# A change to a kernel

A Trainium2 kernel in Tile. Each change is traced through the code before it is run; then its result is given, and at the end why.

## The inputs

From the reference program:

~~~python
kernel_name = 'mk_xattn_ffn_d1_seqx_r4_f78b94'
~~~

The reference program's inputs, by name, type and shape:

~~~text
x: float32 [4, 512, 256]
ctx_1024: float32 [4, 1024, 256]
mask_BxS2_ik0: int32 [4, 1024]
L0_xattn_w_q: float32 [256, 256]
L0_xattn_w_k: float32 [256, 256]
L0_xattn_w_v: float32 [256, 256]
L0_xattn_w_o: float32 [256, 256]
L0_ffn_ln1_weight: float32 [256]
L0_ffn_ln1_bias: float32 [256]
L0_ffn_ln2_weight: float32 [256]
L0_ffn_ln2_bias: float32 [256]
L0_ffn_qkv_weight: float32 [384, 256]
L0_ffn_proj_weight: float32 [256, 256]
L0_ffn_router_weight: float32 [8, 256]
L0_ffn_moe_w1: float32 [8, 256, 512]
L0_ffn_moe_w2: float32 [8, 512, 256]
~~~

## The kernel

This version passes the check below. Parts that the changes do not touch are left out, as marked.

~~~python
from contextlib import ExitStack
import concourse.bass as bass
import concourse.tile as tile
from concourse import mybir
from concourse._compat import with_exitstack
F32 = mybir.dt.float32
I32 = mybir.dt.int32
AF = mybir.ActivationFunctionType
ALU = mybir.AluOpType
AX = mybir.AxisListType
PSUM = bass.MemoryType.PSUM
ENGINE = mybir.EngineType
P = 128
B, S, SK, D = 4, 512, 1024, 256
H, DK, KVH, REP = 16, 16, 4, 4
E, F = 8, 512
NQT = S // P
NKC = SK // P
NC = H // 4
KC = D // P
M = B * NC
EPS = 1e-5
SCALE = 0.25
MASKED = -40000.0
AHEAD = 10
PAIRED = 8 * M - AHEAD
VRING = 12
KRING = 3
# ... lines 29 to 37 stand in the diff
C_ID = C_FOLD + P
C_DEN = C_ID + P
C_SPREAD = C_DEN + NC * H
C_KROWS = C_SPREAD + NC * P
C_QROW = C_KROWS + P
C_MAXROW = C_QROW + P
C_RANK = C_MAXROW + P
C_END = C_RANK + E
class Plan:
# ... lines 47 to 49 left out
    def add(
        self, cost, first, last, f, *args, behind=None, lag=1, also=None, vector=0, slack=0
    ):
        waits = [(n, l) for n, l in ((behind, lag), (also, 1)) if n is not None]
        self.pieces.append([cost, first, last, f, args, waits, None, vector, slack])
        return len(self.pieces) - 1
    def chain(self, first, last, pieces, behind=None, other=()):
        slack = last - first - sum(p[1] for p in pieces)
        at = first
        chain = []
        for n, (cost, lag, vector, f, args) in enumerate(pieces):
            at += lag
            behind = self.add(
                cost,
                at,
                at + max(slack * (n + 1) // len(pieces), 0),
                f,
                *args,
# ... lines 68 to 72 left out
            chain.append(behind)
        return chain
    def spread(self, start, end):
        steps = {T: [] for T in range(start, end)}
        left = sorted(range(len(self.pieces)), key=lambda n: (self.pieces[n][2], n))
        for T in range(start, end):
            rate, total = 0.0, 0.0
            for n in left:
# ... lines 81 to 83 left out
            for n in list(left):
                cost, first, last, f, args, waits, _, vector, _ = self.pieces[n]
                done = [(self.pieces[k][6], lag) for k, lag in waits]
                if first > T or not all(d is not None and d + lag <= T for d, lag in done):
                    continue
                if last > T and cost and taken and taken + cost / 2 > rate:
                    continue
                if last > T and vector and taken_vector + vector > self.VECTOR:
                    continue
                self.pieces[n][6] = T
                left.remove(n)
                taken += cost
                taken_vector += vector
        assert not left, [self.pieces[n] for n in left]
        self.level(start, end)
        for n in sorted(range(len(self.pieces)), key=lambda n: (self.pieces[n][2], n)):
            steps[self.pieces[n][6]].append(tuple(self.pieces[n][3:5]))
        return steps
    @staticmethod
    def length(T, cost, vector):
        if T < 0:
            return 0.1 * (cost + vector)
        own, vectors = (3.3, 2.5) if T < PAIRED else (2.2, 0.0)
        tensor = max(own + cost, 4.0 + 0.2 * cost if T < PAIRED else 0.0)
        late = max(vectors + vector - tensor, 0.0)
        return tensor + 0.7 * late + 0.1 * cost**2 + 0.05 * vector**2
    def level(self, start, end):
        cost, vector = dict.fromkeys(range(start, end), 0.0), dict.fromkeys(range(start, end), 0.0)
        follow = {n: [] for n in range(len(self.pieces))}
        for n, piece in enumerate(self.pieces):
            cost[piece[6]] += piece[0]
            vector[piece[6]] += piece[7]
# ... lines 116 to 121 left out
        while moved:
            moved = False
            for n, piece in enumerate(self.pieces):
                at = piece[6]
# ... lines 126 to 158 left out
):
    nc = tc.nc
    keep = ctx.enter_context(tc.tile_pool(name="keep", bufs=1))
    k2 = ctx.enter_context(tc.tile_pool(name="k2", bufs=2))
    k3 = ctx.enter_context(tc.tile_pool(name="k3", bufs=3))
    psw = ctx.enter_context(tc.tile_pool(name="psw", bufs=4, space=PSUM))
    pss = ctx.enter_context(tc.tile_pool(name="pss", bufs=3, space=PSUM))
    pso = ctx.enter_context(tc.tile_pool(name="pso", bufs=1, space=PSUM))
# ... lines 167 to 173 left out
    xt = keep.tile([P, B, NQT, D], F32, name="xt")
# ... lines 175 to 177 left out
    router_sb = keep.tile([P, KC, E], F32, name="router_sb")
    ln_sb = keep.tile([P, 4, KC], F32, name="ln_sb")
    power = keep.tile([P, 1], F32, name="power")
    shared = keep.tile([P, SHARED], F32, name="shared")
    given = [0]
    def part(n, size):
        at = [given[0] + size * i for i in range(n)]
        given[0] += n * size
        return [shared[:, a : a + size] for a in at]
# ... lines 187 to 192 left out
    [qaug_even] = part(1, NQT * SLOT)
# ... lines 194 to 198 left out
    [rows_a] = part(1, FIRST * ROW)
    qaug_odd = rows_a[:, 0 : NQT * SLOT]
    ks_ring = xTe_ring = part(2, D)
    q1_ring = h_ring = part(2, S)
# ... lines 203 to 206 left out
    def turn(ring):
        n = turns[id(ring)] = turns.get(id(ring), -1) + 1
        return ring[n % len(ring)]
    nc.gpsimd.memset(power, -0.5)
    def power_of(v, n, tag, name):
        r = k2.tile([P, n], F32, tag=f"r{tag}", name=f"r{name}")
        nc.gpsimd.tensor_tensor(r, v, power.to_broadcast([P, n]), ALU.pow)
        return r
    def newton(v, r, n, tag, name):
        s = k2.tile([P, n], F32, tag=f"s{tag}", name=f"s{name}")
        nc.vector.scalar_tensor_tensor(s, v, -0.5, r, ALU.mult, ALU.mult)
        nc.vector.tensor_tensor(s, s, r, ALU.mult)
        nc.vector.scalar_tensor_tensor(r, s, 1.5, r, ALU.add, ALU.mult)
    def statistics(src, n, tag, name):
        st = k2.tile([P, n, 6], F32, tag=f"st{tag}", name=f"st{name}")
        mv = k2.tile([P, n, 2], F32, tag=f"mv{tag}", name=f"mv{name}")
        for i in range(n):
            nc.vector.bn_stats(st[:, i, :], src(i))
            nc.vector.bn_aggr(mv[:, i, :], st[:, i, :])
        return mv
    def transposed(dst, src, name, weight=None):
        ps = bank(name)
        for c in range(KC):
            for i in range(2):
                n = 2 * c + i
                nc.tensor.transpose(
                    ps[:, n * P : (n + 1) * P], src(i)[:, c * P : (c + 1) * P], ident
                )
        if weight is None:
            nc.scalar.copy(dst.rearrange("p c m -> p (c m)"), ps)
        else:
            for c in range(KC):
                nc.scalar.activation(
                    dst[:, c, :],
# ... lines 241 to 243 left out
                    scale=ln_sb[:, weight, c : c + 1],
                )
    def wide(name, tag="wide", bufs=2):
        return k2.tile([P, KC, 2 * P], F32, tag=tag, name=name, bufs=bufs)
    def numbers(name, pattern, base, per_partition=0):
        n = 1
        for _, count in pattern:
            n *= count
        i = k2.tile([P, 64], I32, tag="numbers", name=f"{name}_i", bufs=1)
        nc.gpsimd.iota(i[:, 0:n], pattern=pattern, base=base, channel_multiplier=per_partition)
        f = keep.tile([P, n], F32, name=name)
# ... lines 255 to 267 stand in the diff
        nc.gpsimd.affine_select(
            before, ones, pattern=[[1, P]], compare_op=ALU.is_gt, fill=0.0, base=0, channel_multiplier=-1
        )
# ... lines 271 to 277 stand in the diff
        nc.vector.tensor_tensor(
            earlier,
            rank.unsqueeze(1).to_broadcast([P, E, E]),
            rank.unsqueeze(2).to_broadcast([P, E, E]),
            ALU.is_gt,
        )
    def fill(e):
        filled.append(
            nc.sync.dma_start(
                out=table[e * TOKENS : (e + 1) * TOKENS, :].rearrange("(k p) w -> p k w", p=P),
                in_=named["zeros"].unsqueeze(1).to_broadcast([P, TOKENS // P, ROW]),
            )
        )
    def after(inst, others):
        for o in others:
            tc.add_manual_dep(
                inst.ins,
                o.ins.name,
                mybir.DependencyInfo(mybir.DependencyClass.Sync, mybir.DependencyReason.DATA),
                reason="rows of a table",
            )
    keys, values = {}, {}
    HALF = 2 * H
    def norms_of(b, h):
        n = f"n{b}_{h}"
        mv = statistics(lambda i: xt[:, b, 2 * h + i, :], 2, "n", n)
        v = k2.tile([P, 2, 2], F32, tag="vn", name=f"v{n}")
        nc.vector.tensor_scalar(v[:, 0, :], mv[:, :, 1], EPS, None, ALU.add)
        nc.vector.reciprocal(v[:, 1, :], v[:, 0, :])
        nc.vector.tensor_tensor(v[:, 1, :], v[:, 1, :], mv[:, :, 1], ALU.mult)
        nc.vector.tensor_scalar(v[:, 1, :], v[:, 1, :], EPS, None, ALU.add)
        flat = v.rearrange("p a t -> p (a t)")
        return mv, flat, power_of(flat, 4, "n", n)
    def norms_end(b, h, mv, flat, r):
        n = f"{b}_{h}"
        newton(flat, r, 4, "n", f"n{n}")
        both = k2.tile([P, 2], F32, tag="both", name=f"both{n}")
        back = k2.tile([P, 2], F32, tag="back", name=f"back{n}")
        minus = k2.tile([P, 2], F32, tag="minus2", name=f"minus2{n}")
        nc.vector.tensor_tensor(both, r[:, 0:2], r[:, 2:4], ALU.mult)
        nc.vector.tensor_tensor(back, flat[:, 2:4], r[:, 2:4], ALU.mult)
        nc.vector.scalar_tensor_tensor(minus, mv[:, :, 0], -1.0, both, ALU.mult, ALU.mult)
        return both, back, minus
    late = {}
    def products_of(name, b):
        if b < B - 1:
            return k2.tile([P, B - 1, HALF, DK], F32, tag="pr", name=name, bufs=1)
        return late["pool"].tile([P, B, HALF, DK], F32, tag="prlast", name=name, bufs=2)
    def half(b, h):
        n = f"{b}_{h}"
        last = b == B - 1
        mv, *rest = norms_of(b, h)
        yield "D1.7 G1.1"
        both, back, minus = norms_end(b, h, mv, *rest)
        t0 = 2 * h
        if last:
            yield "D1.1!"
        hn = k2.tile([P, 2, D], F32, tag="hn", name=f"hn{n}")
        for i in range(2):
            src = xt[:, b, t0 + i, :]
            of = slice(i, i + 1)
            if last:
                nc.scalar.activation(
                    hn[:, i, :], src, AF.Identity, bias=minus[:, of], scale=both[:, of]
                )
            else:
                nc.vector.tensor_scalar(
                    hn[:, i, :], src, mv[:, i, 0:1], both[:, of], ALU.subtract, ALU.mult
                )
        yield "A1.2!"
        hT = wide(f"hT{n}")
        transposed(hT, lambda i: hn[:, i, :], f"psh{n}", 0)
        yield "P0.5 A1.1!"
        if h == 0:
            keys[b] = keep.tile([P, NQT, KVH * DK], F32, tag=f"keys{b}", name=f"keys{b}")
            values[b] = keep.tile([P, NQT, KVH * DK], F32, tag=f"values{b}", name=f"values{b}")
        q = k2.tile([P, 2, D], F32, tag="q", name=f"q{n}", bufs=1)
        for i in range(2):
# ... lines 356 to 365 left out
            copy = nc.scalar.copy if last else nc.vector.tensor_copy
# ... lines 367 to 378 left out
        if b == 0:
            yield
            yield
            yield
            at = k2.tile([P, HALF, DK], F32, tag="at", name=f"at{n}", bufs=1)
            nc.gpsimd.tensor_copy(grouped(at), of_batch(values, 0))
            yield
        else:
            def engine(j):
                return nc.vector if b >= 2 and j % 2 else nc.gpsimd
            pr = products_of(f"pr{n}", b)
            for j in range(b + 1):
                engine(j).tensor_tensor(
# ... lines 392 to 394 left out
                    ALU.mult,
                )
            yield "D1.5|G2.4"
            sc = k2.tile([P, B, HALF], F32, tag="sc", name=f"sc{n}")[:, 0 : b + 1, :]
            top = k2.tile([P, HALF], F32, tag="top", name=f"top{n}")
            by_head = sc.rearrange("p j n -> p n j")
            over = [P, b + 1, HALF]
            nc.vector.tensor_reduce(sc, pr[:, 0 : b + 1], AX.X, ALU.add)
            nc.vector.tensor_reduce(top, by_head, AX.X, ALU.max)
            nc.vector.tensor_tensor(sc, sc, top.unsqueeze(1).to_broadcast(over), ALU.subtract)
            if last:
                yield "D3!"
            nc.scalar.activation(sc, sc, AF.Exp, scale=SCALE)
            yield "A2.9"
            nc.vector.tensor_reduce(top, by_head, AX.X, ALU.add)
            nc.vector.reciprocal(top, top)
            nc.vector.tensor_tensor(sc, sc, top.unsqueeze(1).to_broadcast(over), ALU.mult)
            yield "D1"
            at = k2.tile([P, HALF, DK], F32, tag="at", name=f"at{n}", bufs=1)
            pr = products_of(f"pv{n}", b)
            for j in range(b + 1):
                engine(j).tensor_tensor(
                    grouped(pr[:, j] if j or last else at),
# ... lines 418 to 420 left out
                    .unsqueeze(3)
                    .to_broadcast([P, 2 * KVH, REP, DK]),
                    ALU.mult,
                )
            if last:
                yield "D1.5|G2.4"
                nc.vector.tensor_reduce(
                    at.rearrange("p n d -> p (n d)"),
                    pr.rearrange("p j n d -> p (n d) j"),
                    AX.X,
                    ALU.add,
                )
            for j in range(1, 1 if last else b + 1):
                (nc.vector if b == 2 else nc.gpsimd).tensor_tensor(at, at, pr[:, j], ALU.add)
            yield "D2.2!"
        aT = wide(f"aT{n}")
        rows_of = at.rearrange("p (i h) d -> p i (h d)", i=2)
        transposed(aT, lambda i: rows_of[:, i, :], f"psa{n}")
        yield "P0.5 A0.6!"
        h2 = k2.tile([P, 2, D], F32, tag="h2", name=f"h2{n}", bufs=1)
        for i in range(2):
            ps = bank(f"psp{n}_{i}")
# ... lines 443 to 449 left out
                )
            nc.vector.scalar_tensor_tensor(
                h2[:, i, :], hn[:, i, :], back[:, i : i + 1], ps[:, 0:D], ALU.mult, ALU.add
            )
            yield "P0.9 D0.5"
        mv2 = statistics(lambda i: h2[:, i, :], 2, "m", f"m{n}")
        v = k2.tile([P, 2], F32, tag="vm", name=f"vm{n}")
# ... lines 457 to 466 stand in the diff
        for i in range(2):
            nc.vector.tensor_scalar(
                rows[:, i, 0:D], h2[:, i, :], mv2[:, i, 0:1], r[:, i : i + 1], ALU.subtract, ALU.mult
            )
        yield "D1.4!"
        xT = wide(f"xT{n}")
        transposed(xT, lambda i: rows[:, i, :], f"psx{n}", 2)
        yield "P0.5 A1.1!"
# ... lines 475 to 484 left out
        small = [P, 2, E]
        lg = k2.tile(small, F32, tag="lg", name=f"lg{n}")
        m = k2.tile([P, 2, 1], F32, tag="m", name=f"m{n}")
        lgs = ps[:, 0 : 2 * E].rearrange("p (i e) -> p i e", e=E)
        nc.vector.tensor_reduce(m, lgs, AX.X, ALU.max)
        nc.vector.tensor_tensor(lg, lgs, m.to_broadcast(small), ALU.subtract)
        if last:
            yield "P1 D0.4!"
        nc.scalar.activation(lg, lg, AF.Exp)
        yield "A2.8"
        nc.vector.tensor_reduce(m, lg, AX.X, ALU.add)
        nc.vector.reciprocal(m, m)
        nc.vector.tensor_tensor(lg, lg, m.to_broadcast(small), ALU.mult)
        cand = k2.tile(small, F32, tag="cand", name=f"cand{n}")
# ... lines 499 to 520 stand in the diff
        nc.tensor.matmul(ps[:, E : 2 * E], before, chosen[:, 1, :], start=True, stop=False)
        nc.tensor.matmul(ps[:, E : 2 * E], ones, chosen[:, 0, :], start=False, stop=True)
        for i in range(2):
            nc.tensor.matmul(
                ps[:, 2 * E : 3 * E], ones, chosen[:, i, :], start=(i == 0), stop=(i == 1)
            )
        place = k2.tile(small, F32, tag="place", name=f"place{n}")
        nc.vector.tensor_tensor(
            place,
            ps[:, 0 : 2 * E].rearrange("p (i e) -> p i e", e=E),
            base.unsqueeze(1).to_broadcast(small),
            ALU.add,
        )
        nc.vector.tensor_tensor(base, ps[:, 2 * E : 3 * E], base, ALU.add)
        nc.vector.tensor_tensor(
            picks, picks, place.unsqueeze(1).to_broadcast([P, 2, 2, E]), ALU.mult
        )
        pos = k2.tile([P, 2, 2], F32, tag="pos", name=f"pos{n}")
# ... lines 539 to 563 stand in the diff
            out=table,
            out_offset=bass.IndirectOffsetOnAxis(ap=index, axis=0),
            in_=rows,
            in_offset=None,
            bounds_check=E * TOKENS - 1,
            oob_is_err=False,
        )
# ... lines 571 to 617 stand in the diff
            ge,
            n.unsqueeze(2).to_broadcast(over),
# ... lines 620 to 635 stand in the diff
            incl.unsqueeze(1).to_broadcast(over),
# ... lines 637 to 680 stand in the diff
            n = at0 + i
            row = nc.sync.value_load(at[0:1, 0, n : n + 1], min_val=0, max_val=E * TOKENS - P)
            inst = nc.sync.dma_start(out=rows[:, i, :], in_=table[bass.ds(row, P), :])
# ... lines 684 to 699 stand in the diff
            nc.sync.dma_start(
                out=w_sb[:, e * n : (e + 1) * n].rearrange("p (c f) -> p c f", f=width),
                in_=source[e].rearrange("(c p) f -> p c f", p=P),
            )
    tc_order = tc.manual_schedule(engines=ORDERED)
    ctx.enter_context(tc_order)
    on, onT, oraw = {}, {}, {}
    def divide(m):
        b, g = divmod(m, NC)
        if g == 0:
            on[b] = keep.tile([P, NQT, D], F32, tag="on", name=f"on{b}")
        ps = bank(f"psd{m}")
        for t in range(NQT):
# ... lines 713 to 715 left out
        o = ps.rearrange("p (t j d) -> p t j d", t=NQT, d=2 * DK)
        rec = k2.tile([P, NQT, 4], F32, tag="rec", name=f"rec{m}")
        nc.vector.reciprocal(rec, o[:, :, :, DK])
        nc.vector.tensor_tensor(
            on[b][:, :, 4 * g * DK : 4 * (g + 1) * DK].rearrange("p t (j d) -> p t j d", d=DK),
            o[:, :, :, 0:DK],
            rec.unsqueeze(3).to_broadcast([P, NQT, 4, DK]),
            ALU.mult,
        )
    def transpose_o(b, h):
        onT[b, h] = wide(f"onT{b}_{h}", "onT", 1)
        transposed(onT[b, h], lambda i: on[b][:, 2 * h + i, :], f"pso{b}_{h}")
    def project_o(b, t):
        h, i = divmod(t, 2)
        ps = bank(f"psp{b}_{t}")
# ... lines 731 to 738 left out
        nc.vector.tensor_tensor(xt[:, b, t, :], ps[:, 0:D], xt[:, b, t, :], ALU.add)
    halves = {(b, h): half(b, h) for b in range(B) for h in range(2)}
    with ExitStack() as actx:
        a1 = actx.enter_context(tc.tile_pool(name="a1", bufs=1))
        a2 = actx.enter_context(tc.tile_pool(name="a2", bufs=2))
        wk_sb, wq_sb, wv_sb = (w.rearrange("p (c m) -> p c m", c=KC) for w in w_ring)
        mask_sb = xn_all[0 : B * NKC, 0:P].bitcast(I32)
# ... lines 746 to 764 left out
        nc.sync.dma_start(out=xt[:, 0], in_=x[0].rearrange("(t p) d -> p t d", p=P))
# ... lines 766 to 769 left out
        for b in range(1, B):
            nc.sync.dma_start(out=xt[:, b], in_=x[b].rearrange("(t p) d -> p t d", p=P))
# ... lines 772 to 809 left out
        def rotate(engine, dst, src, f):
            a = turn(ra_ring).rearrange("p (h d) -> p h d", d=DK)
            r = turn(rb_ring).rearrange("p (h d) -> p h d", d=DK)
            def over(x):
# ... lines 814 to 837 left out
        def project_k(b, kc):
# ... lines 839 to 852 left out
            spot = spots[kc] if b == 0 else kaug[n % KRING]
# ... lines 854 to 858 left out
        def transpose_k(b, kc):
            ps = bank(f"pskt{b}_{kc}")
            spot = spots[kc] if b == 0 else kaug[(b * NKC + kc) % KRING]
# ... lines 862 to 943 left out
        def maximum(m, c, j):
# ... lines 945 to 948 left out
            rows = slice(32 * j, 32 * j + 32)
# ... lines 950 to 963 left out
        def numerators(m, kc, j, own=True):
            b, g = divmod(m, NC)
            rows = slice(32 * j, 32 * j + 32)
# ... lines 967 to 998 left out
        START, END = -AHEAD, 8 * M + 1
# ... lines 1000 to 1006 left out
        for b in range(B):
            first = 32 * b - 32
            if b:
                turned, projected = [], []
                for kc in range(NKC):
                    p = plan.add(
                        0.86,
                        first + (6 if kc > 3 else 1),
                        first + 4 + 11 * kc // 5,
# ... lines 1016 to 1022 left out
                    projected.append(p)
                    turned.append(
                        plan.add(
                            0.45,
                            first,
                            first + 6 + 11 * kc // 5,
# ... lines 1029 to 1037 left out
                for h in range(2):
                    p = plan.add(0, first + 1, first + 3 + 3 * h, statistics_x, b, h, vector=1.4)
                    p = plan.add(
                        0,
                        first + 4,
                        first + 10 + 3 * h,
# ... lines 1044 to 1051 left out
                    x = p = plan.add(
                        0.45, first, first + 12 + 3 * h, transpose_x, b, h, behind=p, lag=2, also=q
                    )
                    for t in (2 * h, 2 * h + 1):
                        q = p = queries[b] = plan.add(
                            0.86, first, first + 13 + 3 * h + t % 2, project_q, b, t, behind=p
                        )
            v = None
            for kc in range(NKC):
                start = 32 * b - 10 + kc if kc >= 4 else kc if b == 1 else 32 * b - 34 + kc
                start = max(start, START + 1)
                last = min(32 * b + kc - 2, 8 * M - 31)
                v = p = plan.add(0.86, start, last, project_v, b, kc, behind=v, lag=0)
                k = projected[kc] if b else None
                if kc == 3 and b + 1 < B:
                    plan.add(0, start, 32 * b + 2, load_ctx, b + 1, 1, behind=p, lag=0, also=k)
                if kc == 7 and b + 2 < B:
                    plan.add(0, start, 32 * b + 6, load_ctx, b + 2, 0, behind=p, lag=0, also=k)
            if b == B - 1:
                continue
            p = divided[b * NC + NC - 1]
            for h in range(2):
                q = plan.add(0.45, 32 * b + 34, 32 * b + 36 + h, transpose_o, b, h, behind=p)
                for t in (2 * h, 2 * h + 1):
                    p = plan.add(
                        0.86, 32 * b + 35, 32 * b + 38 + h, project_o, b, t, behind=q, vector=0.4
# ... lines 1078 to 1084 stand in the diff
                last = start + (28, 34, 0)[b] if b < 2 else END - 2 + h
                chain = plan.chain(start, last, parts, behind=p, other=chain)
                p = None
            if b == 1:
                lists_due = chain[-1]
        for m in range(M):
            if m:
                plan.add(
# ... lines 1093 to 1098 left out
                    behind=queries.get(m // NC),
# ... lines 1100 to 1104 left out
        for e in range(E):
            plan.add(0, 2 + 5 * e, 2 + 5 * e, fill, e)
        first_list = plan_list(keep, FIRST, "a", False)
# ... lines 1108 to 1110 left out
        p = plan.add(0, 8 * M - 8, END - 2, load_list, "a", FIRST, rows_a, behind=p)
# ... lines 1112 to 1146 left out
        for T, work in enumerate(
            (
                ((project_k, 0, 6),),
                ((transpose_k, 0, 4), (project_k, 0, 7)),
                ((transpose_k, 0, 5),),
                ((transpose_k, 0, 6), (transpose_k, 0, 7), (others_memory,)),
            ),
            START,
        ):
            steps[T][0:0] = [(f, args) for f, *args in work]
        for T in range(START, END):
# ... lines 1158 to 1160 left out
            if m >= M:
                for j in range(4):
                    if n < M:
                        numerators(n, kc, j, own=j < 2)
# ... lines 1165 to 1172 left out
                        maximum(m, c, 2 * i + 1)
                    if n >= 0:
                        numerators(n, kc, 2 * i + 1 - half_)
                if half_ == 0 and T >= 1:
                    products(*divmod(T - 1, 8))
            if m < M and c == 7:
                maxima_done(m)
            for f, args in steps.get(T, ()):
# ... lines 1181 to 1186 stand in the diff
        ps = bank(f"psxe{k}")
        for c in range(KC):
            nc.tensor.transpose(ps[:, c * P : (c + 1) * P], x[:, c * P : (c + 1) * P], ident)
        xT_of[k] = turn(xTe_ring).rearrange("p (c m) -> p c m", c=KC)
        for c in range(KC):
            nc.scalar.activation(
                xT_of[k][:, c, :],
                ps[:, c * P : (c + 1) * P],
                AF.Identity,
                bias=ln_sb[:, 3, c : c + 1],
                scale=ln_sb[:, 2, c : c + 1],
            )
    def expert_up(k, c):
        if c == 0:
            weights_of[k] = nc.tensor.value_load(tiles[k][3], min_val=0, max_val=(E - 1) * KC * F)
            ps_of[k] = pss.tile([P, F], F32, tag="s", name=f"psu{k}")
        nc.tensor.matmul(
            ps_of[k],
# ... lines 1205 to 1209 left out
        if c == KC - 1:
            h_of[k] = turn(h_ring)
            nc.scalar.activation(h_of[k], ps_of[k], AF.Gelu_apprx_tanh)
    def expert_h(k):
# ... lines 1214 to 1216 left out
        nc.scalar.copy(h_of[k], ps)
    def expert_down(k, c):
        if c == 0:
            ps_of[k] = pso.tile([P, 512], F32, tag="av", name=f"psy{k}")[:, 0:D]
        for f in range(2 * c, 2 * c + 2):
            nc.tensor.matmul(
                ps_of[k],
                h_of[k][:, f * P : (f + 1) * P],
                w2_sb[:, bass.ds(weights_of[k] + f * D, D)],
                start=(f == 0),
                stop=(f == F // P - 1),
            )
        if c == 0:
# ... lines 1230 to 1251 stand in the diff
        for h in range(2):
            transpose_o(B - 1, h)
            yield "P0.5 A0.6!"
            for t in (2 * h, 2 * h + 1):
                project_o(B - 1, t)
            yield "P1.7 D0.5!"
            begin(halves[B - 1, h], "c")
    def last_list():
        yield from plan_list(epool, LISTS[2], "c", True)
        load_list("c", FIRST, rows_a)
        rest = LISTS[2] - FIRST
        load_list("d", rest, epool.tile([P, rest * ROW], F32, name="rows_d"))
    clock = dict.fromkeys("PADG", 0.0)
    HOP, EARLY = 0.15, 2.5
    going = {}
    def passed(work):
        at = clock["P"]
        for together in work.rstrip("!").split():
            ends = []
            for item in together.split("|"):
                clock[item[0]] = max(clock[item[0]], at) + float(item[1:])
                ends.append(clock[item[0]])
            at = max(ends) + HOP
        return at if work.endswith("!") else at - EARLY
    def begin(work, name=None):
        going[work] = clock["P"], name
    def others():
        for work in list(going):
            while work in going and going[work][0] <= clock["P"]:
                name = going[work][1]
                done = next(work, None)
                if done is None:
                    del going[work]
                    if name == "c" and not any(n == "c" for _, n in going.values()):
                        begin(last_list())
                else:
# ... lines 1288 to 1294 stand in the diff
        (0, expert_x, (), "P0.3 A1"),
    )
    begin(third())
    begin(second())
    others()
    n = 0
    while going or n < len(tiles) + 3:
        if n < len(tiles) or not going:
            for behind, piece, args, work in PIECES:
                k = n - behind
                if not 0 <= k < len(tiles):
                    continue
                piece(k, *args)
                passed(work)
                name, i = tiles[k][0:2]
# ... lines 1310 to 1320 stand in the diff
    inv_freq = (1.0 / 10000.0 ** (np.arange(0, DK, 2, dtype=np.float32) / np.float32(DK))).astype(np.float32)
    angles = np.arange(SK, dtype=np.float32)[:, None] * inv_freq[None, :]
    cos, sin = np.cos(angles).T, np.sin(angles).T
    c[:, C_ID : C_ID + P] = np.eye(P, dtype=np.float32)
    c[:, C_RANK : C_RANK + E] = np.arange(E, 0, -1)
    for j in range(4):
        for d in range(DK):
# ... lines 1328 to 1346 left out
def _laid_out(inputs):
    import numpy as np
    a = {k: np.asarray(v) for k, v in inputs.items()}
    wo = np.zeros((NC, 4, 2 * DK, D), np.float32)
# ... lines 1351 to 1370 left out
def kernel(**inputs):
    import concourse.bacc as bacc
    import numpy as np
    from concourse.bass_utils import run_bass_kernel_spmd
    nc = bacc.Bacc("TRN2", target_bir_lowering=False, num_devices=1)
    arrays, args = {}, []
    for name, a in _laid_out(inputs).items():
        a = np.ascontiguousarray(a)
        arrays[f"in_{name}_dram"] = a
        args.append(
            nc.dram_tensor(
# ... lines 1382 to 1384 left out
    args.append(nc.dram_tensor("out_0_dram", (B, S, D), F32, kind="ExternalOutput").ap())
    with tile.TileContext(nc) as tc:
        kernel_body(tc, *args)
    r = run_bass_kernel_spmd(nc, [arrays], core_ids=[0])
    return r.results[0]["out_0_dram"]
~~~

## The check

Each version is built for the chip and then run in the instruction-level simulator with its race detector on. The run must end, and the outputs must be finite and agree with the reference within bounds. A version can fail by a data race, a semaphore race, a deadlock, NaN or inf, wrong values, a read of memory that it has not written, or a refusal by the build. The simulator fills memory that was never written with NaN and refuses most reads of bytes that still belong to an earlier tile. Tile gives a tile its slot at its first write; tiles of one tag take their slots in the order in which the code first writes them, while other ready work may be reordered; a deadlock over slots is found when the kernel is built.

## Change 1, to the kernel above

~~~diff
--- before.py
+++ after.py
@@ -29,9 +29,9 @@
 ROW = D + E + 1
 TOKENS = B * S
 FAR = 1.0e6
-FIRST, SECOND = 9, 17
+FIRST, SECOND, TILES, EARLY_ALL = 9, 17, 39, 14
 SHARED = 2 * E * KC * F + FIRST * ROW + 2 * D + 2 * S + 3 * D
-LISTS = (FIRST, SECOND - FIRST, 39 - SECOND)
+LISTS = (FIRST, SECOND - FIRST, TILES - SECOND)
 ORDERED = {ENGINE.PE, ENGINE.Activation, ENGINE.DVE, ENGINE.Pool, ENGINE.SP}
 C_ROPE = 0
 C_FOLD = C_ROPE + SK
@@ -255,13 +255,15 @@
         nc.gpsimd.tensor_copy(f, i[:, 0:n])
         return f
     table = tc.dram_tile([E * TOKENS, ROW], F32, name="table")
-    filled, scattered, padded = [], [], []
+    given_rows = tc.dram_tile([2 * TOKENS, D], F32, name="given_rows")
+    filled, scattered, returned = [], [], []
+    gate = keep.tile([P, B, NQT, 2], F32, name="gate")
     named = {}
     def prepare():
-        token = named["token"] = numbers("token", [[P, B * NQT]], 0, 1)
+        named["token"] = numbers("token", [[P, B * NQT]], TOKENS, 1)
         zeros = named["zeros"] = keep.tile([P, ROW], F32, name="zeros")
         nc.gpsimd.memset(zeros, 0.0)
-        nc.gpsimd.tensor_copy(zeros[:, ROW - 1 : ROW], token[:, 0:1])
+        nc.gpsimd.memset(zeros[:, ROW - 1 : ROW], FAR)
         ones = named["ones"] = keep.tile([P, P], F32, name="ones")
         nc.gpsimd.memset(ones, 1.0)
         before = named["before"] = keep.tile([P, P], F32, name="before")
@@ -271,7 +273,6 @@
         base0 = named["base0"] = numbers("base0", [[TOKENS, E]], 0)
         named["count"] = numbers("count", [[1, max(LISTS)]], 0)
         named["full"] = numbers("full", [[P, TOKENS // P]], P)
-        named["pad0"] = numbers("pad0", [[-P, 2], [TOKENS, E]], P - 1, -1)
         base = named["base"] = keep.tile([P, E], F32, name="base")
         nc.gpsimd.tensor_copy(base, base0)
         earlier = named["earlier"] = keep.tile([P, E, E], F32, name="earlier")
@@ -457,10 +458,6 @@
         nc.vector.tensor_scalar(v, mv2[:, :, 1], EPS, None, ALU.add)
         r = power_of(v, 2, "m", f"m{n}")
         nc.gpsimd.tensor_tensor(xt[:, b, t0 : t0 + 2, :], xt[:, b, t0 : t0 + 2, :], h2, ALU.add)
-        nc.sync.dma_start(
-            out=out[b].rearrange("(t p) d -> p t d", p=P)[:, t0 : t0 + 2, :],
-            in_=xt[:, b, t0 : t0 + 2, :],
-        )
         yield "D1.4 G0.7"
         newton(v, r, 2, "m", f"m{n}")
         rows = k2.tile([P, 2, ROW], F32, tag="rows", name=f"rows{n}")
@@ -499,22 +496,23 @@
         left = k2.tile(small, F32, tag="left", name=f"left{n}")
         ranks = rank.unsqueeze(1).to_broadcast(small)
         picks = k2.tile([P, 2, 2, E], F32, tag="picks", name=f"picks{n}")
-        def largest(dst, src):
-            nc.vector.tensor_reduce(m, src, AX.X, ALU.max)
-            nc.vector.tensor_tensor(cand, src, m.to_broadcast(small), ALU.is_equal)
+        def largest(dst, src, k):
+            g = gate[:, b, t0 : t0 + 2, k : k + 1]
+            nc.vector.tensor_reduce(gate[:, b, t0 : t0 + 2, k], src, AX.X, ALU.max)
+            nc.vector.tensor_tensor(cand, src, g.to_broadcast(small), ALU.is_equal)
             nc.vector.tensor_tensor(cand, cand, ranks, ALU.mult)
             nc.vector.tensor_reduce(m, cand, AX.X, ALU.max)
             nc.vector.tensor_tensor(dst, cand, m.to_broadcast(small), ALU.is_equal)
-        largest(picks[:, 0], lg)
+        largest(picks[:, 0], lg, 0)
         yield "D1.7"
         nc.vector.scalar_tensor_tensor(left, picks[:, 0], -2.0, lg, ALU.mult, ALU.add)
-        largest(picks[:, 1], left)
+        largest(picks[:, 1], left, 1)
         chosen = k2.tile(small, F32, tag="chosen", name=f"chosen{n}")
         nc.vector.tensor_tensor(chosen, picks[:, 0], picks[:, 1], ALU.add)
-        nc.vector.tensor_tensor(rows[:, :, D : D + E], lg, chosen, ALU.mult)
+        nc.gpsimd.tensor_copy(rows[:, :, D : D + E], picks[:, 0])
         token = named["token"]
         nc.gpsimd.tensor_copy(rows[:, :, D + E], token[:, NQT * b + t0 : NQT * b + t0 + 2])
-        yield "D1.6 G0.2!"
+        yield "D1.5 G0.4!"
         base, before, ones = named["base"], named["before"], named["ones"]
         ps = bank(f"psr{n}")
         nc.tensor.matmul(ps[:, 0:E], before, chosen[:, 0, :], start=True, stop=True)
@@ -539,25 +537,12 @@
         nc.vector.tensor_reduce(pos, picks, AX.X, ALU.add)
         index = k2.tile([P, 2, 2], I32, tag="index", name=f"index{n}")
         nc.vector.tensor_copy(index, pos)
-        if b == 0 and h == 0:
-            index_of_pads = pads(chosen, place)
         yield "P1.1 D1"
-        if b == 0 and h == 0:
-            for i in range(2):
-                source = products_of(f"padrows{i}", 0)[:, 0].rearrange("p n d -> p (n d)")[:, 0:ROW]
-                nc.gpsimd.memset(source, 0.0)
-                nc.gpsimd.tensor_copy(source[:, ROW - 1 : ROW], token[:, i : i + 1])
-                for e in range(E):
-                    scatter(index_of_pads[:, i, e : e + 1], source, padded, "pads")
-                    if len(padded) == 1:
-                        after(padded[0], filled)
-                    if e % 4 == 3:
-                        yield
         for i in range(2):
             for k in range(2):
                 scatter(index[:, k, i : i + 1], rows[:, i, :], scattered, "rows")
                 if len(scattered) == 1:
-                    after(scattered[0], padded + filled)
+                    after(scattered[0], filled)
             yield "G2.6"
     def scatter(index, rows, group, name):
         inst = nc.gpsimd.indirect_dma_start(
@@ -571,47 +556,16 @@
         tc.declare_no_dep(inst.ins, group=name, reason="each writes rows of its own")
         tc.add_to_no_dep_group(name, inst.ins)
         group.append(inst)
-    def pads(chosen, place):
-        small = [P, 2, E]
-        spot = k2.tile(small, F32, tag="spot", name="spot", bufs=1)
-        big = k2.tile(small, F32, tag="big", name="big", bufs=1)
-        first = k2.tile(small, F32, tag="first", name="first", bufs=1)
-        flat = named["base0"].unsqueeze(1).to_broadcast(small)
-        pad0 = named["pad0"].rearrange("p (i e) -> p i e", e=E)
-        nc.vector.tensor_tensor(first, place, flat, ALU.subtract)
-        nc.vector.tensor_tensor(first, first, pad0, ALU.add)
-        nc.vector.tensor_tensor(spot, first, flat, ALU.is_lt)
-        nc.vector.tensor_tensor(big, spot, chosen, ALU.add)
-        nc.vector.scalar_tensor_tensor(first, big, FAR, first, ALU.mult, ALU.add)
-        index = k2.tile(small, I32, tag="pads", name="pads", bufs=1)
-        nc.vector.tensor_copy(index, first)
-        return index
     PARTS = [
         (0, 1, 1.7), (0, 2, 1.9), (0.45, 1, 0), (1.3, 1, 0.4), (1.3, 1, 0.4), (0, 1, 0), (0, 2, 1.8),
         (0, 1, 0.8), (0, 1, 0), (0.45, 2, 0), (0.86, 1, 0.5), (0.86, 1, 0.5), (0, 1, 1.4),
         (0, 2, 1.3), (0.45, 1, 0), (0.9, 1, 0.4), (0, 1, 1.7), (0, 1, 1.6), (1.1, 1, 1), (0, 1, 0),
         (0, 1, 0),
     ]
-    PADS = [(0, 1, 0), (0, 2, 0), (0, 2, 0), (0, 2, 0)]
-    def cumulated(pool, counts, name):
-        pairs = pool.tile([P, E, E], F32, tag="pairs", name=f"pairs{name}")
-        nc.vector.tensor_tensor(
-            pairs, named["earlier"], counts.unsqueeze(1).to_broadcast([P, E, E]), ALU.mult
-        )
-        excl = pool.tile([P, E], F32, tag="excl", name=f"excl{name}")
-        incl = pool.tile([P, E], F32, tag="incl", name=f"incl{name}")
-        nc.vector.tensor_reduce(excl, pairs, AX.X, ALU.add)
-        nc.vector.tensor_tensor(incl, excl, counts, ALU.add)
-        return excl, incl
     done = keep.tile([P, E], F32, name="done")
     nc.vector.memset(done, 0.0)
     planned = {}
-    def plan_list(pool, T, name, last):
-        base, base0, count = named["base"], named["base0"], named["count"]
-        n = pool.tile([P, E], F32, tag=f"ln{name}", name=f"ln{name}")
-        nc.vector.tensor_tensor(n, base, base0, ALU.subtract)
-        if last:
-            nc.vector.tensor_scalar(n, n, float(P - 1), None, ALU.add)
+    def in_tiles(dst, n, name):
         ge = k2.tile([P, E, TOKENS // P], F32, tag="sc", name=f"ge{name}")
         over = [P, E, TOKENS // P]
         nc.vector.tensor_tensor(
@@ -620,16 +574,39 @@
             named["full"].unsqueeze(1).to_broadcast(over),
             ALU.is_ge,
         )
-        nc.vector.tensor_reduce(n, ge, AX.X, ALU.add)
-        nc.vector.tensor_tensor(n, n, done, ALU.subtract)
-        excl, incl = cumulated(pool, n, name)
-        yield "D1.7"
+        nc.vector.tensor_reduce(dst, ge, AX.X, ALU.add)
+    def rows_so_far(pool, more, name):
+        n = pool.tile([P, E], F32, tag=f"ln{name}", name=f"ln{name}")
+        nc.vector.scalar_tensor_tensor(
+            n, named["base"], more, named["base0"], ALU.add, ALU.subtract
+        )
+        return n
+    def plan_list(pool, T, name, last):
+        base0, count, G = named["base0"], named["count"], 2 * E if last else E
+        n = pool.tile([P, G], F32, tag=f"lh{name}", name=f"lh{name}")
+        if last:
+            start = late["start"]
+            in_tiles(n[:, E:], rows_so_far(pool, P - 1.0, name), name)
+            nc.vector.tensor_tensor(n[:, E:], n[:, E:], start[:, E:], ALU.subtract)
+            nc.vector.tensor_tensor(n[:, 0:E], start[:, E:], start[:, 0:E], ALU.subtract)
+            earlier = late["earlier"]
+        else:
+            start, earlier = done, named["earlier"]
+            in_tiles(n, rows_so_far(pool, 0.0, name), name)
+            nc.vector.tensor_tensor(n, n, done, ALU.subtract)
+        pairs = pool.tile([P, G, G], F32, tag=f"pairs{G}", name=f"pairs{name}")
+        nc.vector.tensor_tensor(pairs, earlier, n.unsqueeze(1).to_broadcast([P, G, G]), ALU.mult)
+        excl = pool.tile([P, G], F32, tag=f"excl{G}", name=f"excl{name}")
+        incl = pool.tile([P, G], F32, tag=f"incl{G}", name=f"incl{name}")
+        nc.vector.tensor_reduce(excl, pairs, AX.X, ALU.add)
+        nc.vector.tensor_tensor(incl, excl, n, ALU.add)
+        yield "D2.2"
         end = pool.tile([P, 1], F32, tag=f"lend{name}", name=f"lend{name}")
-        nc.vector.tensor_scalar(end, incl[:, E - 1 : E], -1.0, None, ALU.add)
+        nc.vector.tensor_scalar(end, incl[:, G - 1 : G], -1.0, None, ALU.add)
         which = pool.tile([P, T], F32, tag=f"which{T}", name=f"which{name}")
         nc.vector.tensor_scalar(which, count[:, 0:T], end, None, ALU.min)
-        past = pool.tile([P, T, E + 1], F32, tag=f"past{T}", name=f"past{name}")
-        over = [P, T, E]
+        past = pool.tile([P, T, G + 1], F32, tag=f"past{T}", name=f"past{name}")
+        over = [P, T, G]
         nc.vector.memset(past[:, :, 0:1], 1.0)
         nc.vector.tensor_tensor(
             past[:, :, 1:],
@@ -637,44 +614,59 @@
             which.unsqueeze(2).to_broadcast(over),
             ALU.is_le,
         )
-        hot = pool.tile([P, T, E], F32, tag=f"hot{T}", name=f"hot{name}")
-        nc.vector.tensor_tensor(hot, past[:, :, 0:E], past[:, :, 1:], ALU.subtract)
-        v = pool.tile([P, E], F32, tag=f"lv{name}", name=f"lv{name}")
-        nc.vector.tensor_tensor(v, done, excl, ALU.subtract)
-        nc.vector.scalar_tensor_tensor(v, v, float(P), base0, ALU.mult, ALU.add)
+        hot = pool.tile([P, T, G], F32, tag=f"hot{T}", name=f"hot{name}")
+        nc.vector.tensor_tensor(hot, past[:, :, 0:G], past[:, :, 1:], ALU.subtract)
+        v = pool.tile([P, G // E, E], F32, tag=f"lv{name}", name=f"lv{name}")
+        flat = v.rearrange("p s e -> p (s e)")
+        nc.vector.tensor_tensor(flat, start, excl, ALU.subtract)
+        nc.vector.scalar_tensor_tensor(
+            v,
+            v,
+            float(P),
+            base0.unsqueeze(1).to_broadcast([P, G // E, E]),
+            ALU.mult,
+            ALU.add,
+        )
         if not last:
             step = pool.tile([P, E], F32, tag=f"lstep{name}", name=f"lstep{name}")
             nc.vector.tensor_scalar(step, excl, -1.0, float(T), ALU.mult, ALU.add)
             nc.vector.tensor_scalar(step, step, 0.0, None, ALU.max)
             nc.vector.tensor_tensor(step, step, n, ALU.min)
             nc.vector.tensor_tensor(done, done, step, ALU.add)
-        yield "D2.2"
+        yield "D2.4"
         sums = pool.tile([P, 2, T], F32, tag=f"sums{T}", name=f"sums{name}")
-        temp = pool.tile([P, T, E], F32, tag=f"temp{T}", name=f"temp{name}")
-        nc.vector.tensor_tensor(temp, hot, v.unsqueeze(1).to_broadcast(over), ALU.mult)
+        temp = pool.tile([P, T, G], F32, tag=f"temp{T}", name=f"temp{name}")
+        nc.vector.tensor_tensor(temp, hot, flat.unsqueeze(1).to_broadcast(over), ALU.mult)
         nc.vector.tensor_reduce(sums[:, 0, :], temp, AX.X, ALU.add)
         nc.vector.scalar_tensor_tensor(
             sums[:, 0, :], which, float(P), sums[:, 0, :], ALU.mult, ALU.add
         )
         nc.vector.tensor_reduce(sums[:, 1, :], past[:, :, 1:], AX.X, ALU.add)
+        if last:
+            nc.vector.scalar_tensor_tensor(
+                sums[:, 1, :], past[:, :, E], -float(E), sums[:, 1, :], ALU.mult, ALU.add
+            )
         nc.vector.tensor_scalar(sums[:, 1, :], sums[:, 1, :], float(KC * F), None, ALU.mult)
         at = pool.tile([P, 2, T], I32, tag=f"list{T}", name=f"list{name}")
         nc.vector.tensor_copy(at, sums)
+        beyond = None
         if last:
-            valid = pool.tile([P, T], F32, tag="valid", name=f"valid{name}")
-            nc.vector.tensor_scalar(valid, count[:, 0:T], end, None, ALU.is_le)
-            nc.vector.tensor_tensor(hot, hot, valid.unsqueeze(2).to_broadcast(over), ALU.mult)
-        planned[name] = hot, at
-        yield "D1.8"
-    tiles, lists, gate, number = [], {}, {}, {}
+            beyond = pool.tile([P, T], F32, tag="beyond", name=f"beyond{name}")
+            nc.vector.tensor_scalar(
+                beyond, count[:, 0:T], end, FAR, ALU.is_gt, ALU.mult
+            )
+            nc.vector.tensor_tensor(hot[:, :, 0:E], hot[:, :, 0:E], hot[:, :, E:], ALU.add)
+        planned[name] = hot[:, :, 0:E], at, beyond
+        yield "D2"
+    tiles, lists, number = [], {}, {}
     def memory_of(name, what, shape, kind):
         return (keep if name == "a" else late["pool"]).tile(
             shape, kind, tag=f"{what}{name}", name=f"{what}{name}"
         )
     def load_list(name, T, memory):
-        hot, at = planned["c" if name == "d" else name]
+        hot, at, beyond = planned["c" if name == "d" else name]
         at0 = FIRST if name == "d" else 0
-        hot = hot[:, at0 : at0 + T, :]
+        of = slice(at0, at0 + T)
         rows = memory.rearrange("p (t w) -> p t w", w=ROW)
         first, end = {"a": (0, 16), "b": (16, 24), "c": (24, 32), "d": (0, 0)}[name]
         for i in range(T):
@@ -684,16 +676,22 @@
             if i == 0:
                 after(inst, scattered[first:end])
             tiles.append((name, i, rows[:, i, :], at[0:1, 1, n : n + 1]))
-        gate[name] = memory_of(name, "gate", [P, T, 1], F32)
         number[name] = memory_of(name, "number", [P, T, 1], I32)
-        lists[name] = rows, hot
+        lists[name] = rows, hot[:, of, :], None if beyond is None else beyond[:, of]
     def gates(name, i0, i1):
-        rows, hot = lists[name]
+        rows, hot, beyond = lists[name]
         of = slice(i0, i1)
-        g8 = k2.tile([P, 9, E], F32, tag="g8", name=f"g8{name}{i0}", bufs=1)[:, 0 : i1 - i0, :]
+        T = i1 - i0
+        g8 = k2.tile([P, LISTS[2] - FIRST, E], F32, tag="g8", name=f"g8{name}{i0}", bufs=1)[:, 0:T, :]
+        to = k2.tile([P, LISTS[2] - FIRST], F32, tag="to", name=f"to{name}{i0}", bufs=1)[:, 0:T]
         nc.vector.tensor_tensor(g8, rows[:, of, D : D + E], hot[:, of, :], ALU.mult)
-        nc.vector.tensor_reduce(gate[name][:, of, 0], g8, AX.X, ALU.add)
-        nc.vector.tensor_copy(number[name][:, of, 0], rows[:, of, D + E])
+        nc.vector.tensor_reduce(to, g8, AX.X, ALU.add)
+        nc.vector.scalar_tensor_tensor(
+            to, to, -float(TOKENS), rows[:, of, D + E], ALU.mult, ALU.add
+        )
+        if beyond is not None:
+            nc.vector.tensor_tensor(to, to, beyond[:, of], ALU.add)
+        nc.vector.tensor_copy(number[name][:, of, 0], to)
     def load_weights(e):
         n = KC * F
         for w_sb, source, width in ((w1_sb, moe_w1, F), (w2_sb, moe_w2, D)):
@@ -1078,7 +1076,7 @@
                     )
             for h in range(2):
                 start = 32 * b + (40 if b < 2 else 38) + 4 * h
-                parts = PARTS[:-2] + PADS + PARTS[-2:] if b + h == 0 else PARTS
+                parts = PARTS
                 if b == 2:
                     parts = parts[: -1 - 5 * h]
                 parts = [(cost, lag, vector, next, (halves[b, h], None)) for cost, lag, vector in parts]
@@ -1181,6 +1179,18 @@
                 f(*args)
     epool = ctx.enter_context(tc.tile_pool(name="experts", bufs=1))
     late["pool"] = epool
+    earlier = late["earlier"] = epool.tile([P, 2 * E, 2 * E], F32, name="earlier2")
+    nc.gpsimd.memset(earlier, 1.0)
+    nc.gpsimd.affine_select(
+        earlier,
+        earlier,
+        pattern=[[1, 2 * E], [-1, 2 * E]],
+        compare_op=ALU.is_gt,
+        fill=0.0,
+        base=0,
+        channel_multiplier=0,
+    )
+    start = late["start"] = epool.tile([P, 2 * E], F32, name="start")
     xT_of, weights_of, h_of, ps_of = {}, {}, {}, {}
     def expert_x(k):
         x = tiles[k][2]
@@ -1230,22 +1240,51 @@
             return
         name, i, _, _ = tiles[k]
         y = turn(y_ring)
-        nc.scalar.activation(y, ps_of[k], AF.Copy, scale=gate[name][:, i, :])
-        nc.gpsimd.indirect_dma_start(
-            out=out.rearrange("b s d -> (b s) d"),
+        nc.scalar.copy(y, ps_of[k])
+        inst = nc.gpsimd.indirect_dma_start(
+            out=given_rows,
             out_offset=bass.IndirectOffsetOnAxis(ap=number[name][:, i, :], axis=0),
             in_=y,
             in_offset=None,
-            bounds_check=TOKENS - 1,
-            oob_is_err=True,
-            compute_op=ALU.add,
-        )
-    ENDS = {"a": (FIRST,), "b": (LISTS[1],), "c": (2, FIRST), "d": (5, LISTS[2] - FIRST)}
+            bounds_check=2 * TOKENS - 1,
+            oob_is_err=False,
+        )
+        tc.declare_no_dep(inst.ins, group="results", reason="each writes rows of its own")
+        tc.add_to_no_dep_group("results", inst.ins)
+        returned.append(inst)
+    def final(b):
+        y = epool.tile([P, 2, NQT, D], F32, tag="prlast", name=f"y{b}", bufs=2)
+        for h in range(2):
+            of = slice(2 * h, 2 * h + 2)
+            for k in range(2):
+                row = k * TOKENS + b * S + 2 * h * P
+                inst = nc.sync.dma_start(
+                    out=y[:, k, of, :],
+                    in_=given_rows[row : row + 2 * P, :].rearrange("(t p) d -> p t d", p=P),
+                )
+                if h + k == 0:
+                    after(inst, {0: returned[0:early], B - 1: returned[early:]}.get(b, ()))
+        yield "G4"
+        for h in range(2):
+            of = slice(2 * h, 2 * h + 2)
+            for t in (2 * h, 2 * h + 1):
+                for k, dst, add in ((0, y[:, 0, t, :], xt[:, b, t, :]), (1, y[:, 1, t, :], y[:, 0, t, :])):
+                    nc.vector.scalar_tensor_tensor(
+                        dst, y[:, k, t, :], gate[:, b, t, k : k + 1], add, ALU.mult, ALU.add
+                    )
+            nc.sync.dma_start(
+                out=out[b].rearrange("(t p) d -> p t d", p=P)[:, of, :], in_=y[:, 1, of, :]
+            )
+            yield "D1.9"
+    early = SECOND + EARLY_ALL
+    ENDS = {"a": (FIRST,), "b": (LISTS[1],), "c": (2, FIRST), "d": (LISTS[2] - FIRST,)}
     def second():
         yield from halves[2, 0]
         yield from halves[2, 1]
         yield from plan_list(epool, LISTS[1], "b", False)
         load_list("b", LISTS[1], epool.tile([P, LISTS[1] * ROW], F32, name="rows_b"))
+        in_tiles(start[:, E:], rows_so_far(epool, P - 1.0, "till"), "till")
+        nc.vector.tensor_copy(start[:, 0:E], done)
     def third():
         divide(M - 1)
         yield "A0.7 P0.5 D0.8!"
@@ -1288,7 +1327,7 @@
                     going[work] = passed(done), name
     PIECES = (
         (3, expert_down, (0,), "P0.9"),
-        (3, expert_down, (1,), "P0.9 A0.5 G1.6"),
+        (3, expert_down, (1,), "P0.9 A0.5 G1.2"),
         (2, expert_h, (), "P0.5 A0.6"),
         (1, expert_up, (0,), "P0.9"),
         (1, expert_up, (1,), "P0.9 A0.65"),
@@ -1310,11 +1349,16 @@
                 starts = (0,) + ENDS[name]
                 if piece is expert_x and i in starts:
                     gates(name, i, starts[starts.index(i) + 1])
+                if piece is expert_down and args == (1,) and len(returned) == early:
+                    for b in range(B - 1):
+                        begin(final(b))
                 others()
             n += 1
         else:
             clock["P"] = min(at for at, _ in going.values())
             others()
+    for _ in final(B - 1):
+        pass
 def _constants():
     import numpy as np
     c = np.zeros((P, C_END), np.float32)
~~~

### Trace

1. Hunks in order.
- Constants: TILES 39 and EARLY_ALL 14 are named; LISTS stays (9, 8, 22).
- Setup: DRAM tile `given_rows` [4096, 256], list `returned`, SBUF tile `gate` [P, 4, 4, 2]; token numbers start at TOKENS; the last column of `zeros` is FAR; `pad0` goes.
- `half`: the early store of `xt` goes; `largest` writes `gate`; rows carry the first pick's one-hot; pad scatters go.
- `pads`, PADS and `cumulated` go; `in_tiles` and `rows_so_far` come; `plan_list` takes 16 groups in its last form and returns `beyond`.
- `load_list`/`gates`: a destination number replaces the gate.
- Chain: `parts = PARTS`.
- Late set-up: `earlier2` and `start` in `epool`.
- `expert_down`: plain scatter into `given_rows`, no-dep group "results".
- `final(b)`: tag `prlast`, bufs=2, SP loads, DVE adds, SP store.
- `second` computes "till"; the main loop begins `final(0..2)` once `len(returned) == early`, and runs `final(3)` at the end.

2. Numbering. Token column is 2048 + t. `gates` forms `to` = onehot·hot, then `to * -2048 + column`: first pick gives t, second gives t + 2048. A filler row has zeros and FAR, so 1e6 exceeds `bounds_check=2 * TOKENS - 1` and is dropped. A repeated tail tile adds FAR through `beyond`; at most 2e6, exact in fp32. Every row 0..4095 is written exactly once.

3. Gate values. The first trip takes max of `lg` into `gate[..., 0]`; `left` subtracts 2 at the pick, so the second maximum is the second's own probability. `g` is [P,2,1], broadcast to [P,2,8]; the reduce output [P,2] fits. `rows[:, :, D : D + E]` copies `picks[:, 0]` before `picks` is multiplied by `place`; both touch tracked SBUF tiles. Legal for Pool: no PSUM operand.

4. Removed pads. The pad block held four yields (8 scatters per i, one yield each fourth, two i). PADS held four entries. Both leave together, so 21 parts still serve a half. `after(padded[0], filled)` goes too; `after(scattered[0], filled)` keeps the wait, and fills are placed at T = 2 + 5e, at most 37, while half (0,0) starts at 40. All eight are in `filled`.

5. Are there enough full tiles for a and b? After 2048 rows at least (2048 − 1016)/128 = 8.06, hence 9; after 3072 at least 16.06, hence 17. No repeat occurs in a or b, so `beyond` None is right. Ceilings: (3072 + 1016)/128 gives 31 = 17 + 14, and (4096 + 1016)/128 gives 39. The constants agree.

6. Last plan. G = 16. `start[:, 0:E]` is `done` after b, `start[:, E:]` the ceiling at "till". Group g < 8 counts till − done, group 8+e counts the rest. `past[:, :, E]` is `incl[7] <= which`, so subtracting 8 turns group 8+e into e. `v` = (start − excl)·128 + base0, and `which*128 + v` is the tile's row. `hot` halves are added after `temp` used them. Shapes hold: `pairs16`, `past` [P,22,17].

Could "till" see batch 3's base update? It comes three yields after plan b reads `base`; half (3,0) begins only after third's divide, transpose and projection, and has many yields before its update. The clocks make that order likely but are not fully summable from the printed lines.

7. `gates` sizes: g8 is [P, 13, 8]; "d" now has (0, 13), so T = 13 fits; "a" uses 9.

8. Ordering of `final`'s reads. For b = 0 the first load takes `after(inst, returned[0:31])`; loads of b = 1, 2 follow on SP, which `ORDERED` holds in code order, so the wait covers them. For b = 3 the wait is on `returned[31:]`, eight entries, with SP already past the first 31. Sync deps on completion of the scatters cover DMA landing. Rows of batches 0..2 all lie in the first 31 tiles by step 5.

9. Slots of `final`. Shape [P, 2, 4, 256] is 2048 floats, as is `products_of`'s [P, 4, 32, 16]; same tag and `bufs=2`. The half-3 products are finished before list c is planned, so both slots become free without needing anything from `final`.

Now the three finals. At `len(returned) == 31` the loop does `begin(final(b))` for 0, 1, 2, each stored with time `clock["P"]`, then calls `others()`. Question: does final(0) finish before final(2) starts?

`others` walks `list(going)` and advances a work while its time is at most `clock["P"]`. final(0): y0 gets slot 0 by its first SP load; four loads, then `yield "G4"`. `passed("G4")` makes clock G = max(G, P) + 4, at = that + 0.15, returns at − 2.5, thus at least P + 1.65. That exceeds P, so final(0) pauses before any DVE add or store. final(1): time P, y1 takes slot 1, four SP loads, pauses later still. final(2): time P as well, so in the same call it emits the loads into y2, third tile of a two-slot tag.

10. Who frees a slot for y2? y0's last reader is `nc.sync.dma_start(out=out[0]..., in_=y[:, 1, of, :])`, on SP, emitted when final(0) resumes, thus after y2's loads in code order. Likewise y1's stores. `tc.manual_schedule(engines=ORDERED)` contains `ENGINE.SP`, entered through `ctx` for the rest of the body. So SP must issue y2's first load before y0's and y1's stores; that load needs one of the two slots released; the release needs y0's or y1's store. The cycle closes: y2 load → release of y0 or y1 → that tile's store → behind y2 load on SP.

Could something break it? Only reordering on SP could; steps 4 and 8 of the design themselves rely on SP order, and the name `manual_schedule` with SP in its set states it. The internals of that call are not printed. The store cannot leave by another engine: `final` names `nc.sync`. The pause cannot vanish, since 4 + 0.15 − 2.5 is positive for any clock G.

11. Remaining places. `ps_of[k]` read by `nc.scalar.copy` is legal. `affine_select` with [[1,16],[-1,16]] yields 1 where the outer index exceeds the inner, matching strict prefix sums. The `scalar_tensor_tensor` in `final` has a [P,1] SBUF scalar. The added SBUF is modest: `gate` 128 bytes, `earlier2` 1 KiB, and past/hot/temp double for T = 22; the total cannot be formed.

12. Weighing. Numbering, coverage and ordering of the DRAM rows close. The slot cycle of `prlast` in steps 9 and 10 arises whatever the data and ahead of any simulation, as the build finds slot deadlocks. The uncertain point is only how strictly SP keeps its order. The forecast is a deadlock over the third `y` tile.

Verdict before the run: it deadlocks (chance of passing: 17 in 100).

### Result

The version deadlocked.

~~~text
DeadlockException: Deadlock detected!
Tile y2_8730 (needed by I-8731, InstDMACopy from kernel.py::1261) is waiting for a slot of tag 'prlast' of pool 'experts' (bufs=2); all of that tag's slots are held by y0_8720, y1_8725.
If the tiles on a line above must be live at the same time, raise bufs= for their tag or give some of them another tag.
  line 1430, in kernel: with tile.TileContext(nc) as tc:
~~~

## Trying a fix

Steps 9 and 10 found it: `y2_8730` needs a `prlast` slot (bufs=2) while `y0_8720` and `y1_8725` hold both, because three `final` works start in one `others()` call. The early finals must run one after another, so y0's store precedes y2's loads on SP without more SBUF.

~~~diff
--- before.py
+++ after.py
@@ -1351,6 +1351,5 @@
                     gates(name, i, starts[starts.index(i) + 1])
                 if piece is expert_down and args == (1,) and len(returned) == early:
-                    for b in range(B - 1):
-                        begin(final(b))
+                    begin(work for b in range(B - 1) for work in final(b))
                 others()
             n += 1
~~~

One work now emits final(0) through its stores before y1's loads, and final(1) before y2's, so each reused slot is released by earlier SP instructions. final(3) still follows an empty `going`. Tile sizes and buffer counts stay as they were. The 31-scatter wait stays on the first load. What remains is a fault hidden behind the build: the count at "till", or the race detector's view of late scatters into `given_rows`; these look sound from the printed lines. Chance of passing: 85 in 100.

The patched version passed the check.

The run confirms that emitting the early finals in turn removes the slot deadlock. The patch cures the fault, though the patched version was not run on a chip. It gives up an overlap: y1's loads now follow y0's adds and stores, which two slots alone do not require. Raising `bufs` for `prlast` in both `products_of` and `final` is another place to mend, if SBUF has room; no run tested it.

## Why change 1 failed

The deciding rule is the one that the tool's report states: a tag with two slots cannot serve three tiles that must be live together. Before the change only `products_of` used `prlast` in the printed lines, and the output store read `xt` directly, so no `y` tile held a slot until a later store on SP. That SP's order closes the cycle is read from `ORDERED`; the passing run, which changed only when the finals are emitted, bears it out.

On a chip. The build stops while the instructions are being ordered, so no program exists and nothing reaches a chip.

The trace in hindsight. Steps 9 and 10 decided it, and both hold on the slots and the order of emission. The result settles the doubt left in step 10 and weighed in step 12, whether SP's manual order is strict enough to close the cycle; step 10 had rested there on the unprinted internals of `manual_schedule`.

Step 10 is false in one reference: "steps 4 and 8 of the design themselves rely on SP order". Only step 8 of the trace argues from SP order; step 4 argues from the scatter's dependencies on `filled` and from where the fills are placed.

Step 6 left the order of "till" before batch 3's update as likely, from clocks not fully summed. The deadlock did not test it; the patched version passed with those lines unchanged. No second fault showed.

To carry over. When several generators that share one tag are begun at the same time, count at each tile's first write that tile and the earlier tiles whose last access is emitted only later; if one in-order engine issues that write and those last accesses, the count must not exceed `bufs`.
